# A change to a kernel

A Trainium2 kernel in Tile for eight cores. Each change is traced through the code before it is run; then its result is given, and at the end why.

## The inputs

From the reference program:

~~~python
kernel_name = 'mk_adj_preln_d2_adj_r2_d45499'
_drawn_inputs = setup_float32
def setup_float32(seed: int=0):
    np.random.seed(seed)
    _w = jnp.asarray
    def _rec_inputs():
        import jax
        import jax.numpy as jnp
        _gk = jax.random.key(0)
        x = -8.776e-05 + 1 * jax.random.normal(jax.random.fold_in(_gk, 1), (10000, 128), jnp.float32)
        _a = jax.random.bernoulli(jax.random.fold_in(_gk, 2), 0.0016, (10000, 10000))
        _a = jnp.logical_or(_a, jnp.eye(10000, dtype=bool))
        _af = _a.astype(jnp.float32)
        _af = _af * jax.random.uniform(jax.random.fold_in(_gk, 3), (10000, 10000), jnp.float32, 0.05, 1)
        adj = _af
        return (x, adj)
    x, adj = _rec_inputs()
    def _L0_gnn_setup():
        import jax, jax.numpy as jnp
        import numpy as np
        N_USER = 10000
        N_ITEM = 10000
        HID = 128
        key = jax.random.key(0)
        k1, k2, k3, k4, k5, k6, k7 = jax.random.split(key, 7)
        scale = 1.0 / np.sqrt(HID)
        return {'user_feat': jax.random.normal(k1, (N_USER, HID), dtype=jnp.float32), 'item_feat': jax.random.normal(k2, (N_ITEM, HID), dtype=jnp.float32), 'adj': jax.random.uniform(k3, (N_USER, N_ITEM), dtype=jnp.float32), 'W_item': jax.random.uniform(k4, (HID, HID), dtype=jnp.float32, minval=-scale, maxval=scale), 'b_item': jax.random.uniform(k5, (HID,), dtype=jnp.float32, minval=-scale, maxval=scale), 'W_user': jax.random.uniform(k6, (HID, HID), dtype=jnp.float32, minval=-scale, maxval=scale), 'b_user': jax.random.uniform(k7, (HID,), dtype=jnp.float32, minval=-scale, maxval=scale)}
    _L0_gnn_all = _L0_gnn_setup()
    _L0_gnn_in = {k: v for k, v in _L0_gnn_all.items() if k in ('item_feat', 'W_item', 'b_item', 'W_user', 'b_user')}
    del _L0_gnn_all
    def _L1_gnn_setup():
        import jax, jax.numpy as jnp
        import numpy as np
        key = jax.random.key(0)
        k1, k2, k3, k4 = jax.random.split(key, 4)
        N, F_in, F_out = (4096, 128, 128)
        x = jax.random.normal(k1, (N, F_in), dtype=jnp.float32)
        adj = jax.random.uniform(k2, (N, N), dtype=jnp.float32)
        lim = 1.0 / np.sqrt(F_in)
        W = jax.random.uniform(k3, (F_out, F_in), dtype=jnp.float32, minval=-lim, maxval=lim)
        b = jax.random.uniform(k4, (F_out,), dtype=jnp.float32, minval=-lim, maxval=lim)
        return {'x': x, 'adj': adj, 'W': W, 'b': b}
    _L1_gnn_all = _L1_gnn_setup()
    _L1_gnn_in = {k: v for k, v in _L1_gnn_all.items() if k in ('W', 'b')}
    del _L1_gnn_all
    return {'x': x, 'adj': adj, 'L0_gnn_item_feat': _L0_gnn_in['item_feat'], 'L0_gnn_W_item': _L0_gnn_in['W_item'], 'L0_gnn_b_item': _L0_gnn_in['b_item'], 'L0_gnn_W_user': _L0_gnn_in['W_user'], 'L0_gnn_b_user': _L0_gnn_in['b_user'], 'L1_gnn_W': _L1_gnn_in['W'], 'L1_gnn_b': _L1_gnn_in['b']}
def setup_float32(seed=0):
    import zlib
    import numpy as np
    out = dict(_drawn_inputs(seed))
    spreads = {}
    factors = {}
    for name, (base, spread) in spreads.items():
        noise = np.random.default_rng([zlib.crc32(name.encode()), seed]).standard_normal(out[name].shape)
        drawn = base * np.exp(spread * noise) if base else spread * noise
        out[name] = jnp.asarray(drawn.astype(out[name].dtype))
    for name, factor in factors.items():
        out[name] = (out[name] * factor).astype(out[name].dtype)
    return out
def setup_inputs():
    return {k: jnp.asarray(v).astype(jnp.bfloat16) for k, v in setup_float32(0).items()}
~~~

## The kernel

This version passes the check below.

~~~python
from concourse import mybir
BF16 = mybir.dt.bfloat16
F32 = mybir.dt.float32
U32 = mybir.dt.uint32
ACT = mybir.ActivationFunctionType
ALU = mybir.AluOpType
N = 10000
F = 128
RP = 1250
G = 10
BASE = [128 * g for g in range(9)] + [RP - 128]
EPS = 1e-5
GROUPS = [list(range(8))]
def input_shard_spec():
    rows = ("core_a", "core_b", "hbm")
    return {"x": (rows, None), "adj": (rows, None)}
def kernel(tc, ins, outs):
    nc = tc.nc
    x, adj, item = ins["x"], ins["adj"], ins["L0_gnn_item_feat"]
    out = outs[0]
    from concourse.masks import make_identity
    n_res = 6
    order = list(range(G))
    res = order[G - n_res:]
    dropped = order[: G - n_res]
    mine = [nc.dram_tensor(f"mine{g}", [16, 8 * F], BF16) for g in range(G)]
    chunks = [res, dropped]
    with (
        tc.sbuf_pool(name="const", bufs=1) as cp,
        tc.sbuf_pool(name="adjp", bufs=n_res) as ap_,
        tc.sbuf_pool(name="stage", bufs=3) as sp,
        tc.sbuf_pool(name="work", bufs=2) as wp,
        tc.psum_pool(name="acc0", bufs=2) as pa0,
        tc.psum_pool(name="acc1", bufs=1) as pa1,
        tc.psum_pool(name="psm", bufs=1) as psm,
    ):
        ident = cp.tile([128, 128], BF16, name="ident")
        make_identity(nc, ident[:])
        wT = {}
        for wn in ("L0_gnn_W_item", "L0_gnn_W_user", "L1_gnn_W"):
            w = wp.tile([128, 128], BF16, name="wld")
            nc.scalar.dma_start(out=w[:], in_=ins[wn][:, :])
            pt = psm.tile([128, 128], BF16, name="ptr")
            nc.tensor.transpose(pt[:], w[:], ident[:])
            t = cp.tile([128, 128], BF16, name=f"T{wn}")
            nc.scalar.copy(t[:], pt[:])
            wT[wn] = t
        bias = {}
        for bn in ("L0_gnn_b_item", "L0_gnn_b_user", "L1_gnn_b"):
            t = cp.tile([128, F], BF16, name=f"B{bn}")
            nc.scalar.dma_start(out=t[:], in_=ins[bn].rearrange("(o f) -> o f", o=1)[:, :].to_broadcast([128, F]))
            bias[bn] = t
        epst = cp.tile([128, 1], F32, name="epst")
        nc.vector.memset(epst[:], EPS)
        zero = cp.tile([16, 8 * F], BF16, name="zero")
        nc.vector.memset(zero[:], 0.0)
        nc.scalar.dma_start(out=mine[9][:, :], in_=zero[:])
        itm = cp.tile([128, 80, F + 2], BF16, name="itm")
        nc.gpsimd.memset(itm[:, 72:80, :], 0.0)
        nc.gpsimd.memset(itm[:, :, F:F + 2], 1.0)
        iv = item.rearrange("(r o) f -> r o f", r=8)
        for g in range(G):
            k = 8 if g < 9 else 6
            st = wp.tile([128, 8, F], BF16, name="istage")
            nc.scalar.dma_start(
                out=st[:, 0:k, :],
                in_=iv[:, 128 * g:128 * g + 16 * k, :].rearrange("r (c k) f -> (r c) k f", k=k) if False else
                iv[:, 128 * g:128 * g + 16 * k, :].rearrange("r (c k) f -> r c (k f)", k=k),
            )
            nc.scalar.copy(itm[:, 8 * g:8 * g + k, 0:F], st[:, 0:k, :])
        for r in range(8):
            nc.scalar.dma_start(out=itm[16 * r + 15:16 * r + 16, 78:80, 0:F],
                                in_=iv[r:r + 1, 1248:1250, :])
        sup = cp.tile([128, 80, F], BF16, name="sup")
        xt = cp.tile([128, G, F], BF16, name="xt")
        for g in range(G):
            nc.scalar.dma_start(out=xt[:, g, :], in_=x[BASE[g]:BASE[g] + 128, :])
        hx = cp.tile([128, G, F], F32, name="hx")
        dis = cp.tile([128, G], F32, name="dis")
        def layernorm_relu(src, dst):
            st = wp.tile([128, 6], F32, name="bst")
            nc.vector.bn_stats(st[:], src)
            mv = wp.tile([128, 2], F32, name="bmv")
            nc.vector.bn_aggr(mv[:], st[:])
            sd = wp.tile([128, 1], F32, name="bsd")
            nc.scalar.activation(sd[:], mv[:, 1:2], ACT.Sqrt, bias=epst[:])
            rs = wp.tile([128, 1], F32, name="brs")
            nc.vector.reciprocal(rs[:], sd[:])
            nm = wp.tile([128, 1], F32, name="bnm")
            nc.vector.scalar_tensor_tensor(nm[:], mv[:, 0:1], -1.0, rs[:], ALU.mult, ALU.mult)
            nc.scalar.activation(dst, src, ACT.Relu, bias=nm[:], scale=rs[:])
        def transposed(src):
            pt = psm.tile([128, 128], BF16, name="ptr")
            nc.tensor.transpose(pt[:], src, ident[:])
            t = wp.tile([128, 128], BF16, name="trs")
            nc.scalar.copy(t[:], pt[:])
            return t
        for g in range(G):
            hr = wp.tile([128, F], BF16, name="hr")
            layernorm_relu(xt[:, g, :], hr[:])
            hT = transposed(hr[:])
            py = psm.tile([128, F], F32, name="py")
            nc.tensor.matmul(py[:], hT[:], wT["L0_gnn_W_user"][:], start=True, stop=True)
            nc.vector.tensor_tensor(hx[:, g, :], py[:], bias["L0_gnn_b_user"][:], ALU.add)
        def load_group(g):
            a = ap_.tile([128, 40, 128], U32, name="adjT")
            av = adj[BASE[g]:BASE[g] + 128, :].rearrange("(b r) (q c) -> b q r c", b=4, q=4)
            for b in range(4):
                s = sp.tile([128, 2500], BF16, name="stg")
                for q in range(4):
                    nc.sync.dma_start(out=s[32 * q:32 * q + 32, :], in_=av[b, q])
                s32 = s[:].bitcast(U32).rearrange("p (s u) -> p s u", s=2)
                nc.vector.transpose(
                    a[:, 0:36, 32 * b:32 * b + 32],
                    s32[:, :, 0:576].rearrange("p s (g c t) -> p g t s c", g=9, c=16, t=4))
                nc.vector.transpose(
                    a[:, 36:39, 32 * b:32 * b + 32],
                    s32[:, :, 576:624].rearrange("p s (c t) -> p t s c", t=3))
                nc.vector.transpose(
                    a[:, 39, 32 * b:32 * b + 32],
                    s32[:, :, 579:625:3])
            return a[:].bitcast(BF16).rearrange("p k (m e) -> p k m e", e=2)
        acc1 = [pa1.tile([128, 4, F], F32, name=f"accb{i}") for i in range(3)]
        adjT = {}
        with tc.collective(replica_groups=GROUPS, shared_outs=[sup[:]], sems=G) as cc:
            for g in order:
                aT = load_group(g)
                if g in res:
                    adjT[g] = aT
                acc = pa0.tile([128, F + 1], F32, name="acc")
                for k in range(80):
                    nc.tensor.matmul(acc[:], aT[:, k // 2, :, k % 2], itm[:, k, 0:F + 1],
                                     start=(k == 0), stop=(k == 79))
                ag = wp.tile([128, F], BF16, name="ag")
                nc.scalar.copy(ag[:], acc[:, 0:F])
                rsum = wp.tile([128, 1], F32, name="rsum")
                nc.vector.tensor_copy(rsum[:], acc[:, F:F + 1])
                deg = wp.tile([128, 1], F32, name="deg")
                nc.vector.tensor_scalar(deg[:], rsum[:], 1.0, None, ALU.add)
                isz = wp.tile([128, 1], F32, name="isz")
                nc.vector.tensor_scalar(isz[:], deg[:], 0.0, None, ALU.is_equal)
                dsf = wp.tile([128, 1], F32, name="dsf")
                nc.vector.tensor_tensor(dsf[:], deg[:], isz[:], ALU.add)
                dsq = wp.tile([128, 1], F32, name="dsq")
                nc.scalar.activation(dsq[:], dsf[:], ACT.Sqrt)
                drc = wp.tile([128, 1], F32, name="drc")
                nc.vector.reciprocal(drc[:], dsq[:])
                dneg = wp.tile([128, 1], F32, name="dneg")
                nc.vector.scalar_tensor_tensor(dneg[:], isz[:], -1.0, drc[:], ALU.mult, ALU.mult)
                nc.vector.tensor_tensor(dis[:, g:g + 1], drc[:], dneg[:], ALU.add)
                agT = transposed(ag[:])
                py = psm.tile([128, F], F32, name="py")
                nc.tensor.matmul(py[:], agT[:], wT["L0_gnn_W_item"][:], start=True, stop=True)
                pre = wp.tile([128, F], F32, name="pre")
                nc.vector.scalar_tensor_tensor(pre[:], bias["L0_gnn_b_item"][:], rsum[:], hx[:, g, :],
                                               ALU.mult, ALU.add)
                y = wp.tile([128, F], F32, name="y")
                nc.vector.tensor_tensor(y[:], py[:], pre[:], ALU.add)
                x1 = wp.tile([128, F], F32, name="x1")
                nc.vector.scalar_tensor_tensor(x1[:], y[:], 0.0, xt[:, g, :], ALU.max, ALU.add)
                hr = wp.tile([128, F], BF16, name="hr")
                layernorm_relu(x1[:], hr[:])
                hT = transposed(hr[:])
                ps = psm.tile([128, F], F32, name="py")
                nc.tensor.matmul(ps[:], hT[:], wT["L1_gnn_W"][:], start=True, stop=True)
                sb = wp.tile([128, F], F32, name="sb")
                nc.vector.tensor_tensor(sb[:], ps[:], bias["L1_gnn_b"][:], ALU.add)
                sd = wp.tile([128, F], BF16, name="sd")
                nc.vector.tensor_scalar(sd[:], sb[:], dis[:, g:g + 1], None, ALU.mult)
                nc.vector.scalar_tensor_tensor(hx[:, g, :], sd[:], dis[:, g:g + 1], x1[:], ALU.mult, ALU.add)
                if g < 9:
                    nc.scalar.dma_start(out=mine[g][:, :].rearrange("c (k f) -> (c k) f", k=8), in_=sd[:])
                else:
                    nc.scalar.dma_start(out=mine[g][:, 0:6 * F].rearrange("c (k f) -> c k f", k=6), in_=sd[30:126, :])
                    nc.scalar.dma_start(out=mine[g][15, 6 * F:8 * F].rearrange("(k f) -> k f", k=2), in_=sd[126:128, :])
                dst = sup[:, 8 * g:8 * g + 8, :].rearrange("p k f -> p (k f)")
                inc = cc.remote_dma_broadcast_einops(dst, mine[g][:, :], remote_sem=cc.sems[g],
                                                     repeat="R c f -> S (R c) f")
                cc.wait_inc(cc.sems[g], inc, acquire=[dst])
        slot = {g: (acc1[i // 4], i % 4) for i, g in enumerate(res + dropped)}
        opened = set()
        def l1(g, aT, cols):
            bank, j = slot[g]
            for c in cols:
                for k in range(8 * c, 8 * c + 8):
                    first = id(bank) not in opened
                    opened.add(id(bank))
                    nc.tensor.matmul(bank[:, j, :], aT[:, k // 2, :, k % 2], sup[:, k, :],
                                     start=first, stop=(k == 79), skip_group_check=True)
        for c in range(G):
            for g in res:
                l1(g, adjT[g], [c])
        fin = {}
        def finish(g):
            bank, j = slot[g]
            fo = wp.tile([128, F], BF16, name="fo")
            nc.vector.scalar_tensor_tensor(fo[:], bank[:, j, :], dis[:, g:g + 1], hx[:, g, :], ALU.mult, ALU.add)
            lo = 30 if g == 9 else 0
            n = 128 - lo
            a = off[g]
            nc.sync.dma_start(out=mo[cid[g]][a:a + n, :], in_=fo[lo:128, :])
        off, cid, mo, go = {}, {}, {}, {}
        for i, ch in enumerate(chunks):
            a = 0
            for g in ch:
                off[g], cid[g] = a, i
                a += 98 if g == 9 else 128
            mo[i] = nc.dram_tensor(f"mo{i}", [a, F], BF16)
            go[i] = nc.dram_tensor(f"go{i}", [8, a, F], BF16)
        ov = out.rearrange("(r n) f -> r n f", r=8)
        def ship(i):
            n = mo[i].shape[0]
            with tc.collective(replica_groups=GROUPS, shared_outs=[go[i][:, :, :]], sems=1) as cc:
                inc = cc.remote_dma_broadcast_einops(
                    go[i].flatten() if False else go[i][:, :, :].rearrange("r n f -> (r n f)"),
                    mo[i][:, :].rearrange("n f -> (n f)"),
                    remote_sem=cc.sems[0], repeat="R c -> S (R c)")
                cc.wait_inc(cc.sems[0], inc, acquire=[go[i][:, :, :]])
            g0 = chunks[i][0]
            b0 = 128 * g0
            nc.sync.dma_start(out=ov[:, b0:b0 + n, :], in_=go[i][:, :, :])
        for g in res:
            finish(g)
        ship(0)
        for g in dropped:
            aT = load_group(g)
            l1(g, aT, range(G))
        for g in dropped:
            finish(g)
        ship(1)
~~~

## The check

Each version is built for the chip and then run in the instruction-level simulator with its race detector on. The run must end, and the outputs must be finite and agree with the reference within bounds. A version can fail by a data race, a semaphore race, a deadlock, NaN or inf, wrong values, a read of memory that it has not written, or a refusal by the build. The simulator fills memory that was never written with NaN and refuses most reads of bytes that still belong to an earlier tile. Tile gives a tile its slot at its first write; tiles of one tag take their slots in the order in which the code first writes them, while other ready work may be reordered; a deadlock over slots is found when the kernel is built. The race detector takes semaphore waits and drains, with what follows from them, as order. Queue order serves between TensorE's matmuls and transposes, except in the row-tile case below; on another engine it does not order a compute instruction's write after an earlier compute instruction's read, whatever the distance. It also counts as data races, when nothing orders them, two engines on one PSUM bank and 32-partition quadrant, reads included; two matmuls from different row tiles of one tiling mode into one bank and quadrant; and two Pool instructions in which different Q7 cores both read or both write the same 16 partitions, the cores being counted from each operand's start partition. A wait on an engine's compute instruction covers its earlier compute instructions. Most reads of SBUF or PSUM bytes last written under another tensor's name are refused, padding included.

## Change 1, to the kernel above

~~~diff
--- before.py
+++ after.py
@@ -1,230 +1,288 @@
 from concourse import mybir
+from concourse.masks import make_identity
 BF16 = mybir.dt.bfloat16
 F32 = mybir.dt.float32
 U32 = mybir.dt.uint32
 ACT = mybir.ActivationFunctionType
 ALU = mybir.AluOpType
-N = 10000
 F = 128
 RP = 1250
 G = 10
-BASE = [128 * g for g in range(9)] + [RP - 128]
+NROW = [128] * 9 + [98]
+NK = [8] * 9 + [7]
 EPS = 1e-5
 GROUPS = [list(range(8))]
+BANKS = [[0, 1, 2, 3], [4, 5, 6, 7], [8, 9]]
+SHIPS = [[0, 1], [2, 3], [4, 5], [6, 7], [8], [9]]
+CHUNKS = [(0, 1), (2, 3), (4,), (5, 6), (7, 8), (9,)]
+N_BIG = 23
+N_SMALL = 14
 def input_shard_spec():
     rows = ("core_a", "core_b", "hbm")
     return {"x": (rows, None), "adj": (rows, None)}
 def kernel(tc, ins, outs):
     nc = tc.nc
     x, adj, item = ins["x"], ins["adj"], ins["L0_gnn_item_feat"]
-    out = outs[0]
-    from concourse.masks import make_identity
-    n_res = 6
-    order = list(range(G))
-    res = order[G - n_res:]
-    dropped = order[: G - n_res]
-    mine = [nc.dram_tensor(f"mine{g}", [16, 8 * F], BF16) for g in range(G)]
-    chunks = [res, dropped]
+    ov = outs[0].rearrange("(r n) f -> r n f", r=8)
+    mine = [nc.dram_tensor(f"mine{g}", [16, NK[g] * F], BF16) for g in range(G)]
+    nout = [sum(NROW[g] for g in b) for b in SHIPS]
+    mo = [nc.dram_tensor(f"mo{i}", [n, F], BF16) for i, n in enumerate(nout)]
+    go = [nc.dram_tensor(f"go{i}", [8, n, F], BF16) for i, n in enumerate(nout)]
     with (
         tc.sbuf_pool(name="const", bufs=1) as cp,
-        tc.sbuf_pool(name="adjp", bufs=n_res) as ap_,
+        tc.sbuf_pool(name="adjb", bufs=N_BIG) as apb,
+        tc.sbuf_pool(name="adjs", bufs=N_SMALL) as aps,
         tc.sbuf_pool(name="stage", bufs=3) as sp,
         tc.sbuf_pool(name="work", bufs=2) as wp,
         tc.psum_pool(name="acc0", bufs=2) as pa0,
         tc.psum_pool(name="acc1", bufs=1) as pa1,
         tc.psum_pool(name="psm", bufs=1) as psm,
     ):
-        ident = cp.tile([128, 128], BF16, name="ident")
-        make_identity(nc, ident[:])
-        wT = {}
-        for wn in ("L0_gnn_W_item", "L0_gnn_W_user", "L1_gnn_W"):
-            w = wp.tile([128, 128], BF16, name="wld")
-            nc.scalar.dma_start(out=w[:], in_=ins[wn][:, :])
-            pt = psm.tile([128, 128], BF16, name="ptr")
-            nc.tensor.transpose(pt[:], w[:], ident[:])
-            t = cp.tile([128, 128], BF16, name=f"T{wn}")
-            nc.scalar.copy(t[:], pt[:])
-            wT[wn] = t
-        bias = {}
-        for bn in ("L0_gnn_b_item", "L0_gnn_b_user", "L1_gnn_b"):
-            t = cp.tile([128, F], BF16, name=f"B{bn}")
-            nc.scalar.dma_start(out=t[:], in_=ins[bn].rearrange("(o f) -> o f", o=1)[:, :].to_broadcast([128, F]))
-            bias[bn] = t
-        epst = cp.tile([128, 1], F32, name="epst")
-        nc.vector.memset(epst[:], EPS)
-        zero = cp.tile([16, 8 * F], BF16, name="zero")
-        nc.vector.memset(zero[:], 0.0)
-        nc.scalar.dma_start(out=mine[9][:, :], in_=zero[:])
-        itm = cp.tile([128, 80, F + 2], BF16, name="itm")
-        nc.gpsimd.memset(itm[:, 72:80, :], 0.0)
-        nc.gpsimd.memset(itm[:, :, F:F + 2], 1.0)
-        iv = item.rearrange("(r o) f -> r o f", r=8)
-        for g in range(G):
-            k = 8 if g < 9 else 6
-            st = wp.tile([128, 8, F], BF16, name="istage")
-            nc.scalar.dma_start(
-                out=st[:, 0:k, :],
-                in_=iv[:, 128 * g:128 * g + 16 * k, :].rearrange("r (c k) f -> (r c) k f", k=k) if False else
-                iv[:, 128 * g:128 * g + 16 * k, :].rearrange("r (c k) f -> r c (k f)", k=k),
-            )
-            nc.scalar.copy(itm[:, 8 * g:8 * g + k, 0:F], st[:, 0:k, :])
-        for r in range(8):
-            nc.scalar.dma_start(out=itm[16 * r + 15:16 * r + 16, 78:80, 0:F],
-                                in_=iv[r:r + 1, 1248:1250, :])
-        sup = cp.tile([128, 80, F], BF16, name="sup")
-        xt = cp.tile([128, G, F], BF16, name="xt")
-        for g in range(G):
-            nc.scalar.dma_start(out=xt[:, g, :], in_=x[BASE[g]:BASE[g] + 128, :])
-        hx = cp.tile([128, G, F], F32, name="hx")
-        dis = cp.tile([128, G], F32, name="dis")
-        def layernorm_relu(src, dst):
-            st = wp.tile([128, 6], F32, name="bst")
-            nc.vector.bn_stats(st[:], src)
-            mv = wp.tile([128, 2], F32, name="bmv")
-            nc.vector.bn_aggr(mv[:], st[:])
-            sd = wp.tile([128, 1], F32, name="bsd")
-            nc.scalar.activation(sd[:], mv[:, 1:2], ACT.Sqrt, bias=epst[:])
-            rs = wp.tile([128, 1], F32, name="brs")
-            nc.vector.reciprocal(rs[:], sd[:])
-            nm = wp.tile([128, 1], F32, name="bnm")
-            nc.vector.scalar_tensor_tensor(nm[:], mv[:, 0:1], -1.0, rs[:], ALU.mult, ALU.mult)
-            nc.scalar.activation(dst, src, ACT.Relu, bias=nm[:], scale=rs[:])
-        def transposed(src):
-            pt = psm.tile([128, 128], BF16, name="ptr")
-            nc.tensor.transpose(pt[:], src, ident[:])
-            t = wp.tile([128, 128], BF16, name="trs")
-            nc.scalar.copy(t[:], pt[:])
-            return t
-        for g in range(G):
-            hr = wp.tile([128, F], BF16, name="hr")
-            layernorm_relu(xt[:, g, :], hr[:])
-            hT = transposed(hr[:])
-            py = psm.tile([128, F], F32, name="py")
-            nc.tensor.matmul(py[:], hT[:], wT["L0_gnn_W_user"][:], start=True, stop=True)
-            nc.vector.tensor_tensor(hx[:, g, :], py[:], bias["L0_gnn_b_user"][:], ALU.add)
-        def load_group(g):
-            a = ap_.tile([128, 40, 128], U32, name="adjT")
-            av = adj[BASE[g]:BASE[g] + 128, :].rearrange("(b r) (q c) -> b q r c", b=4, q=4)
-            for b in range(4):
-                s = sp.tile([128, 2500], BF16, name="stg")
-                for q in range(4):
-                    nc.sync.dma_start(out=s[32 * q:32 * q + 32, :], in_=av[b, q])
-                s32 = s[:].bitcast(U32).rearrange("p (s u) -> p s u", s=2)
-                nc.vector.transpose(
-                    a[:, 0:36, 32 * b:32 * b + 32],
-                    s32[:, :, 0:576].rearrange("p s (g c t) -> p g t s c", g=9, c=16, t=4))
-                nc.vector.transpose(
-                    a[:, 36:39, 32 * b:32 * b + 32],
-                    s32[:, :, 576:624].rearrange("p s (c t) -> p t s c", t=3))
-                nc.vector.transpose(
-                    a[:, 39, 32 * b:32 * b + 32],
-                    s32[:, :, 579:625:3])
-            return a[:].bitcast(BF16).rearrange("p k (m e) -> p k m e", e=2)
-        acc1 = [pa1.tile([128, 4, F], F32, name=f"accb{i}") for i in range(3)]
-        adjT = {}
-        with tc.collective(replica_groups=GROUPS, shared_outs=[sup[:]], sems=G) as cc:
-            for g in order:
-                aT = load_group(g)
-                if g in res:
-                    adjT[g] = aT
+        sup = cp.tile([128, 79, F], BF16, name="sup")
+        itm = cp.tile([128, 79, F + 2], BF16, name="itm")
+        with tc.collective(replica_groups=GROUPS, shared_outs=[sup[:]] + [t[:, :, :] for t in go],
+                           sems=G + len(SHIPS)) as cc, tc.manual_schedule():
+            def load(g, h):
+                t = sp.tile([128, 2, 2500], BF16, name="stg")
+                base = 128 * g + 64 * h
+                n = min(64, RP - base)
+                if n == 64:
+                    av = adj[base:base + 64, :].rearrange("(b r) (q c) -> q r b c", b=2, q=4)
+                    for q in range(4):
+                        nc.sync.dma_start(out=t[32 * q:32 * q + 32, :, :], in_=av[q])
+                else:
+                    nc.gpsimd.memset(t[:, 1, :].bitcast(U32), 0)
+                    av = adj[base:base + 32, :].rearrange("r (q c) -> q r c", q=4)
+                    aw = adj[base + 32:base + n, :].rearrange("r (q c) -> q r c", q=4)
+                    for q in range(4):
+                        nc.sync.dma_start(out=t[32 * q:32 * q + n - 32, 1, :], in_=aw[q])
+                    for q in range(4):
+                        nc.sync.dma_start(out=t[32 * q:32 * q + 32, 0, :], in_=av[q])
+                return t
+            def new_tiles():
+                return [(apb if len(c) > 1 else aps).tile([128, 4 * len(c), 128], U32,
+                                                          name="adjB" if len(c) > 1 else "adjS") for c in CHUNKS]
+            def flip(t, tiles, j, b):
+                m = 32 * b
+                c = CHUNKS[j]
+                off = 64 * c[0]
+                u = t[:, b % 2, :].bitcast(U32).rearrange("p (s u) -> p s u", s=2)
+                if j < 5:
+                    nc.vector.transpose(
+                        tiles[j][:, :, m:m + 32],
+                        u[:, :, off:off + 64 * len(c)].rearrange("p s (g c t) -> p g t s c", g=len(c), c=16, t=4))
+                else:
+                    nc.vector.transpose(
+                        tiles[5][:, 0:3, m:m + 32],
+                        u[:, :, off:off + 48].rearrange("p s (c t) -> p t s c", t=3))
+                    nc.vector.transpose(
+                        tiles[5][:, 3, :].bitcast(BF16)[:, m:m + 32],
+                        t[:, b % 2, :].rearrange("p (s v) -> p s v", s=2)[:, :, 1234:1250])
+            def lhs(tiles, k):
+                if k == 78:
+                    return tiles[5][:, 3, :].bitcast(BF16)[:, 0:128]
+                c, i = k // 8, k % 8
+                j = next(j for j, cc_ in enumerate(CHUNKS) if c in cc_)
+                b = 4 * (c - CHUNKS[j][0]) + i // 2
+                return tiles[j][:, b, :].bitcast(BF16).rearrange("p (m e) -> p m e", e=2)[:, :, i % 2]
+            def slots(cols):
+                return [k for c in cols for k in range(8 * c, 8 * c + NK[c])]
+            adjT = {}
+            st0 = [load(0, 0), load(0, 1)]
+            iv = item.rearrange("(r o) f -> r o f", r=8)
+            def load_item(g):
+                k = 8 if g < 9 else 6
+                nc.scalar.dma_start(
+                    out=sup[:, 8 * g:8 * g + k, :],
+                    in_=iv[:, 128 * g:128 * g + 16 * k, :].rearrange("r (c k) f -> r c (k f)", k=k))
+            xt = cp.tile([128, G, F], BF16, name="xt")
+            for g in range(4):
+                load_item(g)
+            nc.scalar.dma_start(out=xt[:, 0:9, :], in_=x[0:1152, :].rearrange("(g p) f -> p g f", p=128))
+            nc.gpsimd.memset(xt[:, 9, :], 0.0)
+            nc.scalar.dma_start(out=xt[0:98, 9, :], in_=x[1152:1250, :])
+            for g in range(4, G):
+                load_item(g)
+            nc.scalar.dma_start(out=sup[:, 78, :], in_=iv[:, 1234:1250, :])
+            wld = {}
+            for wn in ("L0_gnn_W_item", "L0_gnn_W_user", "L1_gnn_W"):
+                wld[wn] = cp.tile([128, 128], BF16, name=f"ld{wn}")
+                nc.gpsimd.dma_start(out=wld[wn][:], in_=ins[wn][:, :])
+            bias = {}
+            for bn in ("L0_gnn_b_item", "L0_gnn_b_user", "L1_gnn_b"):
+                t = cp.tile([128, F], BF16, name=f"B{bn}")
+                nc.gpsimd.dma_start(out=t[:], in_=ins[bn].rearrange("(o f) -> o f", o=1)[:, :].to_broadcast([128, F]))
+                bias[bn] = t
+            ident = cp.tile([128, 128], BF16, name="ident")
+            make_identity(nc, ident[:])
+            ones = cp.tile([128, 128], BF16, name="ones")
+            nc.gpsimd.memset(ones[:], 1.0 / 128)
+            zero = cp.tile([128, 512], BF16, name="zero")
+            nc.gpsimd.memset(zero[:], 0.0)
+            epst = cp.tile([128, 1], F32, name="epst")
+            nc.gpsimd.memset(epst[:], EPS)
+            nc.gpsimd.dma_start(out=mine[9][:, :], in_=zero[0:112, 0:128])
+            nc.vector.memset(itm[:, 0:78, F:F + 2], 1.0)
+            tiles = new_tiles()
+            adjT[0] = tiles
+            def copy_item(g):
+                k = 8 if g < 9 else 6
+                nc.vector.tensor_copy(itm[:, 8 * g:8 * g + k, 0:F], sup[:, 8 * g:8 * g + k, :])
+            def flips(bs, js):
+                for b in bs:
+                    for j in js:
+                        flip(st0[b // 2], tiles, j, b)
+            flips((0,), range(6))
+            copy_item(0)
+            flips((1,), range(6))
+            copy_item(1)
+            mv0 = cp.tile([128, G, 2], F32, name="mv0")
+            for g in range(G):
+                st = wp.tile([128, 6], F32, name="bst")
+                nc.vector.bn_stats(st[:], xt[:, g, :])
+                nc.vector.bn_aggr(mv0[:, g, :], st[:])
+            rs0 = cp.tile([128, G], F32, name="rs0")
+            nm0 = cp.tile([128, G], F32, name="nm0")
+            nc.scalar.activation(rs0[:], mv0[:, :, 1], ACT.Sqrt, bias=epst[:])
+            flips((2,), range(6))
+            nc.vector.reciprocal(rs0[:], rs0[:])
+            nc.vector.scalar_tensor_tensor(nm0[:], mv0[:, :, 0], -1.0, rs0[:], ALU.mult, ALU.mult)
+            for j in range(6):
+                flips((3,), (j,))
+                if j < 3:
+                    copy_item(2 + j)
+            for g in range(5, G):
+                copy_item(g)
+            valid = cp.tile([128, 1], F32, name="valid")
+            nc.vector.tensor_reduce(valid[:], ident[:].rearrange("p (a b) -> p a b", b=16)[:, :, 14:16],
+                                    mybir.AxisListType.XY, ALU.add)
+            nc.vector.tensor_scalar(itm[:, 78, 0:F], sup[:, 78, :], valid[:], None, ALU.mult)
+            nc.vector.tensor_copy(itm[:, 78, F:F + 1], valid[:])
+            def transposed(src, dst):
+                pt = psm.tile([128, 128], BF16, name="ptr")
+                nc.tensor.transpose(pt[:], src, ident[:])
+                nc.scalar.copy(dst, pt[:])
+            acc1 = [pa1.tile([128, len(b), F], F32, name=f"accb{i}") for i, b in enumerate(BANKS)]
+            slot = {g: (acc1[i], j) for i, b in enumerate(BANKS) for j, g in enumerate(b)}
+            for i, b in enumerate(BANKS):
+                nc.tensor.matmul(acc1[i][:].rearrange("p j f -> p (j f)"), zero[:, 0:128], zero[:, 0:128 * len(b)],
+                                 start=True, stop=True, skip_group_check=True)
+            wT = {}
+            for wn in wld:
+                wT[wn] = cp.tile([128, 128], BF16, name=f"T{wn}")
+                transposed(wld[wn][:], wT[wn][:])
+            def layer0_mm(g, acc, cols):
+                for k in slots(cols):
+                    nc.tensor.matmul(acc[:], lhs(adjT[g], k), itm[:, k, 0:F + 1], start=(k == 0), stop=(k == 78))
+            done = set()
+            def layer1(r, c):
+                bank, j = slot[r]
+                done.add((r, c))
+                for k in slots([c]):
+                    nc.tensor.matmul(bank[:, j, :], lhs(adjT[r], k), sup[:, k, :],
+                                     start=False, stop=(k == 78), skip_group_check=True)
+            hTu = cp.tile([128, G, F], BF16, name="hTu")
+            xs = cp.tile([128, G, F], F32, name="xs")
+            dis = cp.tile([128, G], F32, name="dis")
+            def pre(g):
+                hr = wp.tile([128, F], BF16, name="hr")
+                nc.scalar.activation(hr[:], xt[:, g, :], ACT.Relu, bias=nm0[:, g:g + 1], scale=rs0[:, g:g + 1])
+                transposed(hr[:], hTu[:, g, :])
+            def take(seq, n):
+                for _ in range(min(n, len(seq))):
+                    f, a = seq.pop(0)
+                    f(*a)
+            for g in range(G):
+                fl = []
                 acc = pa0.tile([128, F + 1], F32, name="acc")
-                for k in range(80):
-                    nc.tensor.matmul(acc[:], aT[:, k // 2, :, k % 2], itm[:, k, 0:F + 1],
-                                     start=(k == 0), stop=(k == 79))
+                if g == 0:
+                    layer0_mm(0, acc, (0, 1, 2, 3, 4))
+                    for i in range(G):
+                        pre(i)
+                    layer0_mm(0, acc, (5, 6, 7, 8, 9))
+                else:
+                    layer0_mm(g, acc, range(G))
+                if g + 1 < G:
+                    s0, s1 = load(g + 1, 0), load(g + 1, 1)
+                    adjT[g + 1] = nt = new_tiles()
+                    fl = [(flip, (s0, nt, j, b)) for j in (0, 1, 3) for b in (0, 1)]
+                    fl += [(flip, (s0, nt, j, b)) for j in (4, 2, 5) for b in (0, 1)]
+                    fl += [(flip, (s1, nt, j, b)) for b in (2, 3) for j in range(6)]
+                todo = [(layer1, (r, c)) for c in reversed(range(G)) for r in range(G)
+                        if (r, c) not in done and max(r, c + 2) <= g]
+                rsum = wp.tile([128, 1], F32, name="rsum")
+                nc.scalar.copy(rsum[:], acc[:, F:F + 1])
                 ag = wp.tile([128, F], BF16, name="ag")
                 nc.scalar.copy(ag[:], acc[:, 0:F])
-                rsum = wp.tile([128, 1], F32, name="rsum")
-                nc.vector.tensor_copy(rsum[:], acc[:, F:F + 1])
-                deg = wp.tile([128, 1], F32, name="deg")
-                nc.vector.tensor_scalar(deg[:], rsum[:], 1.0, None, ALU.add)
+                dg = wp.tile([128, 128], BF16, name="dg")
+                nc.gpsimd.tensor_scalar(dg[:], ident[:], rsum[:], None, ALU.mult)
+                sq = wp.tile([128, 1], F32, name="sq")
                 isz = wp.tile([128, 1], F32, name="isz")
-                nc.vector.tensor_scalar(isz[:], deg[:], 0.0, None, ALU.is_equal)
-                dsf = wp.tile([128, 1], F32, name="dsf")
-                nc.vector.tensor_tensor(dsf[:], deg[:], isz[:], ALU.add)
-                dsq = wp.tile([128, 1], F32, name="dsq")
-                nc.scalar.activation(dsq[:], dsf[:], ACT.Sqrt)
-                drc = wp.tile([128, 1], F32, name="drc")
-                nc.vector.reciprocal(drc[:], dsq[:])
-                dneg = wp.tile([128, 1], F32, name="dneg")
-                nc.vector.scalar_tensor_tensor(dneg[:], isz[:], -1.0, drc[:], ALU.mult, ALU.mult)
-                nc.vector.tensor_tensor(dis[:, g:g + 1], drc[:], dneg[:], ALU.add)
-                agT = transposed(ag[:])
+                nc.gpsimd.tensor_scalar(isz[:], rsum[:], -1.0, None, ALU.is_equal)
+                nc.gpsimd.tensor_scalar(sq[:], rsum[:], isz[:], 1.0, ALU.add, ALU.add)
+                take(todo, 1)
+                agT = wp.tile([128, 128], BF16, name="agT")
+                transposed(ag[:], agT[:])
+                rt = wp.tile([128, 2], F32, name="rt")
+                nc.scalar.activation(rt[:, 0:1], sq[:], ACT.Sqrt)
+                take(todo, 1)
                 py = psm.tile([128, F], F32, name="py")
-                nc.tensor.matmul(py[:], agT[:], wT["L0_gnn_W_item"][:], start=True, stop=True)
-                pre = wp.tile([128, F], F32, name="pre")
-                nc.vector.scalar_tensor_tensor(pre[:], bias["L0_gnn_b_item"][:], rsum[:], hx[:, g, :],
-                                               ALU.mult, ALU.add)
-                y = wp.tile([128, F], F32, name="y")
-                nc.vector.tensor_tensor(y[:], py[:], pre[:], ALU.add)
-                x1 = wp.tile([128, F], F32, name="x1")
-                nc.vector.scalar_tensor_tensor(x1[:], y[:], 0.0, xt[:, g, :], ALU.max, ALU.add)
+                nc.tensor.matmul(py[:], hTu[:, g, :], wT["L0_gnn_W_user"][:], start=True, stop=False)
+                nc.tensor.matmul(py[:], ones[:], bias["L0_gnn_b_user"][:], start=False, stop=False)
+                nc.tensor.matmul(py[:], dg[:], bias["L0_gnn_b_item"][:], start=False, stop=False)
+                nc.tensor.matmul(py[:], agT[:], wT["L0_gnn_W_item"][:], start=False, stop=True)
+                take(fl, 6)
+                x1 = xs[:, g, :]
+                nc.vector.scalar_tensor_tensor(x1, py[:], 0.0, xt[:, g, :], ALU.max, ALU.add)
+                st = wp.tile([128, 6], F32, name="bst")
+                nc.vector.bn_stats(st[:], x1)
+                mv = wp.tile([128, 2], F32, name="bmv")
+                nc.vector.bn_aggr(mv[:], st[:])
+                nc.scalar.activation(rt[:, 1:2], mv[:, 1:2], ACT.Sqrt, bias=epst[:])
+                take(fl, 0)
+                ri = wp.tile([128, 2], F32, name="ri")
+                nc.vector.reciprocal(ri[:], rt[:])
+                nm = wp.tile([128, 1], F32, name="nm")
+                nc.vector.scalar_tensor_tensor(nm[:], mv[:, 0:1], -1.0, ri[:, 1:2], ALU.mult, ALU.mult)
+                nc.vector.scalar_tensor_tensor(dis[:, g:g + 1], isz[:], 0.0, ri[:, 0:1], ALU.is_equal, ALU.mult)
                 hr = wp.tile([128, F], BF16, name="hr")
-                layernorm_relu(x1[:], hr[:])
-                hT = transposed(hr[:])
-                ps = psm.tile([128, F], F32, name="py")
-                nc.tensor.matmul(ps[:], hT[:], wT["L1_gnn_W"][:], start=True, stop=True)
-                sb = wp.tile([128, F], F32, name="sb")
-                nc.vector.tensor_tensor(sb[:], ps[:], bias["L1_gnn_b"][:], ALU.add)
+                nc.scalar.activation(hr[:], x1, ACT.Relu, bias=nm[:], scale=ri[:, 1:2])
+                take(todo, 4)
+                hT = wp.tile([128, 128], BF16, name="hT")
+                transposed(hr[:], hT[:])
+                take(todo, 1)
+                ps = psm.tile([128, F], F32, name="ps")
+                nc.tensor.matmul(ps[:], ones[:], bias["L1_gnn_b"][:], start=True, stop=False)
+                nc.tensor.matmul(ps[:], hT[:], wT["L1_gnn_W"][:], start=False, stop=True)
                 sd = wp.tile([128, F], BF16, name="sd")
-                nc.vector.tensor_scalar(sd[:], sb[:], dis[:, g:g + 1], None, ALU.mult)
-                nc.vector.scalar_tensor_tensor(hx[:, g, :], sd[:], dis[:, g:g + 1], x1[:], ALU.mult, ALU.add)
+                nc.scalar.activation(sd[:], ps[:], ACT.Copy, scale=dis[:, g:g + 1])
                 if g < 9:
                     nc.scalar.dma_start(out=mine[g][:, :].rearrange("c (k f) -> (c k) f", k=8), in_=sd[:])
                 else:
-                    nc.scalar.dma_start(out=mine[g][:, 0:6 * F].rearrange("c (k f) -> c k f", k=6), in_=sd[30:126, :])
-                    nc.scalar.dma_start(out=mine[g][15, 6 * F:8 * F].rearrange("(k f) -> k f", k=2), in_=sd[126:128, :])
-                dst = sup[:, 8 * g:8 * g + 8, :].rearrange("p k f -> p (k f)")
+                    nc.scalar.dma_start(out=mine[g][:, 0:6 * F].rearrange("c (k f) -> c k f", k=6), in_=sd[0:96, :])
+                    nc.scalar.dma_start(out=mine[g][14:16, 6 * F:7 * F], in_=sd[96:98, :])
+                dst = sup[:, 8 * g:8 * g + NK[g], :].rearrange("p k f -> p (k f)")
                 inc = cc.remote_dma_broadcast_einops(dst, mine[g][:, :], remote_sem=cc.sems[g],
                                                      repeat="R c f -> S (R c) f")
                 cc.wait_inc(cc.sems[g], inc, acquire=[dst])
-        slot = {g: (acc1[i // 4], i % 4) for i, g in enumerate(res + dropped)}
-        opened = set()
-        def l1(g, aT, cols):
-            bank, j = slot[g]
-            for c in cols:
-                for k in range(8 * c, 8 * c + 8):
-                    first = id(bank) not in opened
-                    opened.add(id(bank))
-                    nc.tensor.matmul(bank[:, j, :], aT[:, k // 2, :, k % 2], sup[:, k, :],
-                                     start=first, stop=(k == 79), skip_group_check=True)
-        for c in range(G):
-            for g in res:
-                l1(g, adjT[g], [c])
-        fin = {}
-        def finish(g):
-            bank, j = slot[g]
-            fo = wp.tile([128, F], BF16, name="fo")
-            nc.vector.scalar_tensor_tensor(fo[:], bank[:, j, :], dis[:, g:g + 1], hx[:, g, :], ALU.mult, ALU.add)
-            lo = 30 if g == 9 else 0
-            n = 128 - lo
-            a = off[g]
-            nc.sync.dma_start(out=mo[cid[g]][a:a + n, :], in_=fo[lo:128, :])
-        off, cid, mo, go = {}, {}, {}, {}
-        for i, ch in enumerate(chunks):
-            a = 0
-            for g in ch:
-                off[g], cid[g] = a, i
-                a += 98 if g == 9 else 128
-            mo[i] = nc.dram_tensor(f"mo{i}", [a, F], BF16)
-            go[i] = nc.dram_tensor(f"go{i}", [8, a, F], BF16)
-        ov = out.rearrange("(r n) f -> r n f", r=8)
-        def ship(i):
-            n = mo[i].shape[0]
-            with tc.collective(replica_groups=GROUPS, shared_outs=[go[i][:, :, :]], sems=1) as cc:
+                take(fl, 6)
+                nc.vector.scalar_tensor_tensor(xs[:, g, :], sd[:], dis[:, g:g + 1], x1, ALU.mult, ALU.add)
+                take(fl, 99)
+                take(todo, 99)
+            for i, b in enumerate(SHIPS):
+                fo = wp.tile([128, 2, F], BF16, name="fo")
+                for j, r in enumerate(b):
+                    for c in range(G):
+                        if (r, c) not in done:
+                            layer1(r, c)
+                    bank, jj = slot[r]
+                    nc.vector.scalar_tensor_tensor(fo[:, j, :], bank[:, jj, :], dis[:, r:r + 1], xs[:, r, :],
+                                                   ALU.mult, ALU.add)
+                n = NROW[b[0]]
+                nc.scalar.dma_start(out=mo[i][:, :].rearrange("(j p) f -> p j f", p=n), in_=fo[0:n, 0:len(b), :])
                 inc = cc.remote_dma_broadcast_einops(
-                    go[i].flatten() if False else go[i][:, :, :].rearrange("r n f -> (r n f)"),
-                    mo[i][:, :].rearrange("n f -> (n f)"),
-                    remote_sem=cc.sems[0], repeat="R c -> S (R c)")
-                cc.wait_inc(cc.sems[0], inc, acquire=[go[i][:, :, :]])
-            g0 = chunks[i][0]
-            b0 = 128 * g0
-            nc.sync.dma_start(out=ov[:, b0:b0 + n, :], in_=go[i][:, :, :])
-        for g in res:
-            finish(g)
-        ship(0)
-        for g in dropped:
-            aT = load_group(g)
-            l1(g, aT, range(G))
-        for g in dropped:
-            finish(g)
-        ship(1)
+                    go[i][:, :, :].rearrange("r n f -> (r n f)"), mo[i][:, :].rearrange("n f -> (n f)"),
+                    remote_sem=cc.sems[G + i], repeat="R c -> S (R c)")
+                cc.wait_inc(cc.sems[G + i], inc, acquire=[go[i][:, :, :]])
+                b0 = 128 * b[0]
+                nc.sync.dma_start(out=ov[:, b0:b0 + nout[i], :], in_=go[i][:, :, :])
~~~

### Trace

**1. The diff in order.**
- Header: `N` and `BASE` go; `NROW`, `NK`, `BANKS`, `SHIPS`, `CHUNKS`, `N_BIG`=23 and `N_SMALL`=14 arrive.
- DRAM: `mine9` shrinks to 7 slots; there are six `mo`/`go` pairs.
- Pools: `adjp` is split into `adjb` and `adjs`; `stg` doubles.
- `sup` and `itm` become 79 slots. `sup` first stages items.
- One collective with 16 semaphores covers everything under `tc.manual_schedule()`.
- `load`/`flip`/`lhs` replace `load_group`, and group 9 starts at row 1152 with zero padding.
- Biases enter by matmul, and `acc1` is opened by zero matmuls.
- `layer1` runs inside the group loop, with `fl` and `todo` interleaved.
- Shipping uses `cc.sems[G+i]`.

**2. SBUF space, in bytes per partition.** Adjacency: 23×4096 + 14×2048 = 122880. Stage: 10000 rounds to 10016, times 3 = 30048. Const: sup 20224, itm 20544, xt 2560, loaded weights 768, biases 768, ident 256, ones 256, zero 1024, wT 768, hTu 2560, xs 5120, plus epst 32, mv0 96, rs0 64, nm0 64, valid 32, dis 64 = 55200. Work: six 256-byte tags, fo 512, eight 32-byte tags = 2304, times 2 = 4608. Total 212736, against 208 KiB = 212992. It fits by 256 bytes, if the roughly 208 KiB the Trainium skill gives is exact.

**3. PSUM.** `acc` takes 2 banks, `accb0..2` take 3, and `ptr`, `py`, `ps` take 3. That is 8 of 8.

**4. Do the big slots deadlock?** Each group writes four big tiles, for columns (0,1), (2,3), (5,6), (7,8). `todo` at trip g admits c ≤ g−2 and r ≤ g, and `take(todo, 99)` empties it.
- Trip 3 writes group 4: 20 alive. It then frees (0,1) of groups 0–3, leaving 16.
- Trip 4: 20, then 19. Trip 5: 23, exactly full; its todos then free (2,3) of 0–5 and (0,1) of 5, leaving 16.
- Trip 6: 20, then 18. Trip 7: 22, then 20.
- Trip 8 needs 24. Its first two `take(todo, 1)` run (0,6) and (1,6). Column 5 of those groups was done in trip 7, so two (5,6) tiles are freed before `take(fl, 6)` first writes j=0,1,3. The fourth big tile comes after seven todos.

No first write depends on a later reader.

**5. Small slots.** Two per group: trip 5 reaches 14, full. Trip 6 needs two more, for j=4 and 2,5 in the second batch. (Chunks 2 and 5 are the small ones; j=4 is big.) Seven todos precede that batch, and `reversed(range(G))` puts (0..6, 4) first, so seven (4,) tiles are free. Trips 7 and 8 reach 11 and 12. This closes.

**6. Stage slots.** `st0` uses two; trip 0's `s0` takes the third and `s1` waits for `st0[0]`, whose flips on b=0,1 stand earlier in the code. Each trip drains `fl` with `take(fl, 99)` before the next load. No cycle.

**7. Does the adjacency layout match the items?** Partition after the flip is 32q+16s+c = 16r+c. Columns are 128g+8c+2t+e, slot 8g+2t+e, and the item DMA gives row 128g+8c+k. For g=9: 1152+6c+2t+e in slots 72–77, matching k=6. The tail slot reads columns 1234+c of each half; its items are rows 1234..1249, so only c=14,15 are new. `valid` sums ident columns 14:16 of each block of 16, giving 1 exactly there, and both the items and the row-sum column are masked. `lhs` for k=78 reads the 128 bf16 values that four flips wrote.

**8. Tail of `sup`.** `mine[9]` is zeroed from `zero[0:112, 0:128]`, 14336 elements = 16×896, then rows c=14,15 of slot 6 get `sd[96:98]`, rows 1248 and 1249. Other c hold zero, so repeated columns add nothing. The shapes differ only in grouping.

**9. Unwritten bytes?** Group 9, h=1: n=34; `memset` clears t[:,1], DMA fills 2 rows per quarter, and slot 0 gets 32. `xt[:, 9, :]` is cleared before 98 rows arrive. Padded rows have rsum 0, hence sq=1 and finite statistics. `itm[:, 78, F+1]` is never written, but reads stop at F+1 exclusive. `copy_item` covers 0,1, then 2–4, then 5–9. For single ships only `fo[:, 0]` is both written and read.

**10. Accumulation.** The opening matmul writes whole used columns of each `accb` with zeros and sets the bits. All later ones use `start=False`, so no clear destroys a neighbour's sum, as the Trainium skill's PSUM page warns. `py` opens once, then takes three accumulating matmuls. `ones`=1/128 over 128 equal rows restores the bias exactly. `dg` rounds rsum to bf16, an error near 0.003 on that term.

**11. Arithmetic.** isz tests rsum = −1; sq = rsum+isz+1; dis = (isz==0)·1/sqrt. It equals the old form. In-place `xs` update is one element in, one out, aligned. The Pool operands are SBUF only and all start at partition 0, so each core keeps its own partitions.

**12. Bank collisions.** In the ships DVE reads `bank[:, 0, :]` while TensorE next writes slot 1 of the same bank. Both go through the one `accb` tile, and Tile serialises same-bank accesses within a tensor. `manual_schedule` is not shown, but its name concerns order rather than semaphores.

**13. Does a peer overwrite staged items?** `load_item` writes `sup` and `copy_item` reads it inside the collective, while peers broadcast into `sup[:, 0:8]` in their trip 0. Locally the broadcast names `dst`, so Tile sees the earlier read. Across cores the order needs a ready signal that follows the local `copy_item`. Ready signals exist, and peers wait for them; whether one is raised per broadcast after `dst`'s accesses or once at entry is not in the printed lines. If at entry, this is a data race. Later chunks have the same exposure only for the items; `layer1` reads follow the arrival.

**14. Semaphores.** Index g for 0–9, then G+i for 10–15: each is used once, so no wait mixes increments. Waits depend only on earlier program points of the same trip on every core.

**15. Operands.** `tensor_reduce` with axis third and `ACT.Copy` with a pointer scale are new forms; ACTIVATE takes a per-partition scale. The argument order cannot be closed from the lines.

**16. Weighing.** Slots, layout, PSUM and initialisation close by count. The riskiest new access is the staging of items in `sup`, closed only if the ready signal behind `remote_dma_broadcast_einops(dst, ...)` follows earlier accesses of `dst`. The 256-byte margin comes second. The forecast is a pass, with a data race as the main alternative.

Verdict before the run: it passes the check (chance of passing: 70 in 100).

### Result

The version failed with a data race.

~~~text
concourse.bass_interp.WorkerRaceCondition: Worker process crashed during simulation: 1 (exit code 1), 2 (exit code 1), 3 (exit code 1), 5 (exit code 1), 6 (exit code 1), 7 (exit code 1), 8 (exit code 1)
Worker 1 raised bass_rust.RaceCondition: Multi-core race on sup_118: prior op issued by core 0, current op issued by core 3 (detected on core 0)
WRITE(sup_118) without proper synchronization with prior op READ(sup_118) which is core 0 DVE instruction #9, but this WRITE is only synchronized with core 0 DVE instructions through #0.
Prior Instruction I-188 : DVE TensorCopy wait:S[DMAHOSTGEN0_88]>=16 out=[dt.bfloat16@itm_119_set:[[10270, 128], [130, 8], [1, 128]]] in=[dt.bfloat16@sup_118_set:[[10112, 128], [1, 1024]]]  layer=timed_kernel
Current Instruction I-476 :  PL RemoteDMABroadcastHostgenTriggerAnt wait:S[monotonic_255]>=R[Pool_monotonic_255_cnt] out=[dt.bfloat16@sup_118_set:[[10112, 128], [1, 1024]]] in=[dt.bfloat16@mine0_set:[[1, 1], [1, 16384]]] contiguous_bytes=2048 remote_sem=101 remote_sem_name=collective_0_88 local_sem_update=SyncUpdate(sync_type='semaphore', id=138, ant_name='DMAHOSTGEN1_88', update_mode='sem-add-imm', update_value=16, update_reg=None) src_stride_d=0 src_stride_i=2048 src_stride_j=0 dst_stride_s=4194304 dst_stride_i=262144 dst_stride_j=0 dim_i=16 dim_j=1 dst_shared=False cce=0 cce_dtype=0 replica [cut]
Prior Instruction Traceback:
File "kernel.py", line 136, in kernel
copy_item(0)
File "kernel.py", line 130, in copy_item
nc.vector.tensor_copy(itm[:, 8 * g:8 * g + k, 0:F], sup[:, 8 * g:8 * g + k, :])
Current Instruction Traceback:
File "kernel.py", line 265, in kernel
inc = cc.remote_dma_broadcast_einops(dst, mine[g][:, :], remote_sem=cc.sems[g],
~~~

## Trying a fix

Step 13 found this: the READ of `sup_118` by core 0's DVE instruction #9 is `copy_item(0)`, while core 3's broadcast writes those 1024 elements, synchronized only through #0. Item staging can leave `sup`; slot 78 shares the slip. Briefly borrowed `adjB` slots add no space.

~~~diff
--- before.py
+++ after.py
@@ -91,8 +91,9 @@
             st0 = [load(0, 0), load(0, 1)]
             iv = item.rearrange("(r o) f -> r o f", r=8)
+            ist = [apb.tile([128, 16, F], BF16, name="adjB") for _ in range(5)]
             def load_item(g):
                 k = 8 if g < 9 else 6
                 nc.scalar.dma_start(
-                    out=sup[:, 8 * g:8 * g + k, :],
+                    out=ist[g // 2][:, 8 * (g % 2):8 * (g % 2) + k, :],
                     in_=iv[:, 128 * g:128 * g + 16 * k, :].rearrange("r (c k) f -> r c (k f)", k=k))
             xt = cp.tile([128, G, F], BF16, name="xt")
@@ -104,5 +105,5 @@
             for g in range(4, G):
                 load_item(g)
-            nc.scalar.dma_start(out=sup[:, 78, :], in_=iv[:, 1234:1250, :])
+            nc.scalar.dma_start(out=ist[4][:, 14, :], in_=iv[:, 1234:1250, :])
             wld = {}
             for wn in ("L0_gnn_W_item", "L0_gnn_W_user", "L1_gnn_W"):
@@ -128,5 +129,6 @@
             def copy_item(g):
                 k = 8 if g < 9 else 6
-                nc.vector.tensor_copy(itm[:, 8 * g:8 * g + k, 0:F], sup[:, 8 * g:8 * g + k, :])
+                nc.vector.tensor_copy(itm[:, 8 * g:8 * g + k, 0:F],
+                                      ist[g // 2][:, 8 * (g % 2):8 * (g % 2) + k, :])
             def flips(bs, js):
                 for b in bs:
@@ -157,5 +159,5 @@
             nc.vector.tensor_reduce(valid[:], ident[:].rearrange("p (a b) -> p a b", b=16)[:, :, 14:16],
                                     mybir.AxisListType.XY, ALU.add)
-            nc.vector.tensor_scalar(itm[:, 78, 0:F], sup[:, 78, :], valid[:], None, ALU.mult)
+            nc.vector.tensor_scalar(itm[:, 78, 0:F], ist[4][:, 14, :], valid[:], None, ALU.mult)
             nc.vector.tensor_copy(itm[:, 78, F:F + 1], valid[:])
             def transposed(src, dst):
~~~

Before its broadcasts arrive, `sup` is no longer touched, so peers have no item read to race. Five staging tiles of 4096 bytes fit the `adjB` slots; with group 0 they make nine of 23, and their last readers precede trip 0, so the later full count stays 23. The total stays 212736 bytes. The risks are a tag with two shapes and a fault in the later trips that the first race hid. Chance of passing: 77 in 100.

The patched version was refused by the build.

~~~text
(StreamTranspose: I-186)Source Kernel "test_kernel:timed_kernel"File "kernel.py",line 71 [INTERNAL_ERROR] [NCC_IXCG824] StreamTranspose src pattern num_elem must be 1 - Please open a support ticket at https:/issues/new. You may also be able to obtain more information using the 'XLA_IR_DEBUG' and 'XLA_HLO_DEBUG' environment variables.
~~~

### A second try, on top of the first

The refusal says nothing of `sup` and names no line of the first patch, so another fault now shows. Line 71 is the transpose under `if j < 5`. I-186 is likely the first flip: `copy_item(0)` was I-188 behind seven transposes, and five tiles were added. With two columns its source has four free dimensions, g=2, t=4, s=2, c=16. The original's g=9 form was accepted against 36 destination blocks. What separates them is likely the outer counts: 2 and 8 are both even and fit a two-port mode, 9 and 36 do not. The original's `p t s c` form has three dimensions and was accepted with equal outer counts. A repair has to leave the fourth count at 1, so each column gets its own transpose. This mends every chunk below 5; chunk 5 already has that form.

~~~diff
--- before.py
+++ after.py
@@ -69,7 +69,8 @@
                 u = t[:, b % 2, :].bitcast(U32).rearrange("p (s u) -> p s u", s=2)
                 if j < 5:
-                    nc.vector.transpose(
-                        tiles[j][:, :, m:m + 32],
-                        u[:, :, off:off + 64 * len(c)].rearrange("p s (g c t) -> p g t s c", g=len(c), c=16, t=4))
+                    for i in range(len(c)):
+                        nc.vector.transpose(
+                            tiles[j][:, 4 * i:4 * i + 4, m:m + 32],
+                            u[:, :, off + 64 * i:off + 64 * i + 64].rearrange("p s (c t) -> p t s c", t=4))
                 else:
                     nc.vector.transpose(
~~~

Each transpose now reads 4 by 2 by 16 elements and writes four blocks of 32, in the order that `lhs` expects. `flip` stays one entry of `fl`, so first writes, slot counts and space do not move. The open risks are the two-byte tail transpose, which the original did not have, whether the compiler's rule is the count of dimensions, and a simulator fault in the later trips. The three-dimensional precedent weighs most. Chance of passing: 76 in 100.

The patched version passed the check.

The pass bears out both patches: item staging outside `sup` removes the raced read, and one-column transposes are accepted. It cures the race and the refusal; the patched version was not run on a chip. It does not prove the two-port reading, which was a guess at the compiler's rule, nor that I-186 was the first flip. Nor does a repair have to leave the fourth count at 1, as the second try says: the kernel before the change passed with 9 there. Given up are five `adjB` slots during staging and the single transpose of a two-column chunk.

## Why change 1 failed

The message gives the first half of the deciding rule: a remote write must be ordered after the receiver's earlier read. Its report of what the write was synchronized with, together with the passing run, supports the second half: permission given at the collective's entry covers only what stands before it, and `copy_item` stands after it. Before the change items went through `istage` into `itm`, and `sup` had no access before the broadcasts.

On a chip no harm is shown by the printed code or the message: a peer sends only after its own layer-0 sum and tail for group 0, while the read stands early in the receiver's DVE stream.

The refusal of the first patched version names a transpose that change 1 already had, and change 1 got past the build with it, so the form alone does not explain the refusal. In the first patched version the build refused the transpose on line 71, and in the second it accepts `p t s c`. Before the change the `p g t s c` form with g=9 was accepted too, so four free dimensions alone are not what it refuses. The runs do not settle the rule further.

The trace in hindsight. Step 13 found the right pair and named the result if readiness is given at entry. It then left that open, and step 16 assumed the favourable case, a signal per broadcast following accesses of `dst`. The printed code leaned the other way: `shared_outs=[sup[:]] + ...` is declared once, on `tc.collective`, and the earlier kernel opened that context with `sup` untouched. Step 13's remark that Tile sees the local read covers only the core's own send. Its sentence on later chunks goes too far. In trip 2 `take(todo, 1)` runs `layer1(0, 0)`, which waits for every core's first broadcast, and each core sends that only after its layer-0 sum of group 0 has read all of `itm`. Sends from trip 2 on are therefore ordered after all the item copies. Only chunks 0 and 1 were exposed, and slot 78 did not share the fault, although the first try says so.

Step 14 treats `cc.wait_inc` as a wait in the program; by default it executes nothing, and later accesses of the acquired buffer wait. Step 7 checks where the flips put the data, and step 15 lists new operand forms, but neither asks whether the build takes the rewritten transpose source.

The space total of 212736 bytes and the slot counts recount correctly. The margin named second is no fault: the patched version keeps the same total and passed.

To carry over. When a change stages other data in a buffer listed in `shared_outs`, check that the last local access of that staging stands before the collective is entered, or that the peers' writes are ordered after it in another way, such as by an earlier exchange; a local dependency on the broadcast's `dst` does not order a peer's write. When it also resizes an access pattern, compare the new dimensions with a form that the build has accepted.
